# A change to a kernel

A Trainium2 kernel in Tile for eight cores. Each change is traced through the code before it is run; then its result is given, and at the end why.

## The inputs

From the reference program:

~~~python
kernel_name = 'mk_early_fusion_d1_tok_img1024_r4_c20d71'
~~~

The reference program's inputs, by name, type and shape, before any split over the cores:

~~~text
x: bfloat16 [64, 3, 112, 112]
txt: bfloat16 [64, 32, 256]
L0_tok_W1: bfloat16 [768, 256]
L0_tok_b1: bfloat16 [256]
L0_tok_W2: bfloat16 [256, 256]
L0_tok_b2: bfloat16 [256]
L0_attn_w_attn: bfloat16 [768, 256]
L0_attn_w_proj: bfloat16 [256, 256]
L0_ffn_ln1_w: bfloat16 [256]
L0_ffn_ln1_b: bfloat16 [256]
L0_ffn_ln2_w: bfloat16 [256]
L0_ffn_ln2_b: bfloat16 [256]
L0_ffn_attn_gate_w: bfloat16 [256, 8]
L0_ffn_q_w: bfloat16 [8, 256, 128]
L0_ffn_q_b: bfloat16 [8, 128]
L0_ffn_k_w: bfloat16 [256, 128]
L0_ffn_k_b: bfloat16 [128]
L0_ffn_v_w: bfloat16 [256, 128]
L0_ffn_v_b: bfloat16 [128]
L0_ffn_o_w: bfloat16 [8, 128, 256]
L0_ffn_o_b: bfloat16 [8, 256]
L0_ffn_rel_table: bfloat16 [129, 128]
L0_ffn_ff_gate_w: bfloat16 [256, 16]
L0_ffn_ff_w1: bfloat16 [16, 256, 128]
L0_ffn_ff_b1: bfloat16 [16, 128]
L0_ffn_ff_w2: bfloat16 [16, 128, 256]
L0_ffn_ff_b2: bfloat16 [16, 256]
~~~

## The kernel

This version passes the check below.

~~~python
from contextlib import nullcontext
import concourse.bass as bass
import concourse.tile as tile
from concourse import bass_isa, mybir
from concourse.masks import make_identity
BF = mybir.dt.bfloat16
F32 = mybir.dt.float32
AF = mybir.ActivationFunctionType
ALU = mybir.AluOpType
AX = mybir.AxisListType
NI = 8
T = 81
NT = NI * T
D = 256
P = 108
NTILE = NT // P
EPS = 1e-5
SHIFT = 56.0
RC_LO, RC_HI = 1e-36, 1e33
NPE = (5, 10)
ACT_E = (6, 8, 10, 12, 14)
EORD = tuple(range(16))
LAG = 2
PEG = (0, 1, 2, 3)
AHEAD = {("consts", 1): -200}
GRP = (((0, 3),), ((0, 2), (2, 1)))
def input_shard_spec():
    return {
        "x": (("core_a", "core_b", "hbm"), None, None, None),
        "txt": (("core_a", "core_b", "hbm"), None, None),
    }
def kernel(tc: tile.TileContext, ins: dict, outs: list) -> None:
    nc = tc.nc
    out = outs[0]
    W = {k: v for k, v in ins.items()}
    with (
        tc.tile_pool(name="const", bufs=1) as cp,
        tc.tile_pool(name="work", bufs=2) as wp,
        tc.tile_pool(name="psa", bufs=1, space=bass.MemoryType.PSUM) as ppa,
        tc.tile_pool(name="ps2", bufs=2, space=bass.MemoryType.PSUM) as pp2,
        tc.tile_pool(name="ps1", bufs=2, space=bass.MemoryType.PSUM) as pp1,
    ):
        ecm = tc.tile_pool(name="early", bufs=1)
        ep = ecm.__enter__()
        def ps_acc():
            return ppa.tile([128, 1024], F32, name="acc")
        def ps_up():
            return pp2.tile([128, 512], F32, name="up")
        half_now = [1]
        def ps_one(shape, dt=F32):
            return pp1.tile(shape, dt, name="one%d" % half_now[0])
        xs = ep.tile([112, 3, 8, 112], BF, name="xs")
        xap = ins["x"][:, :, :, :].rearrange("b c (gq py) w -> b gq c (py w)", py=8)
        for c in range(3):
            nc.sync.dma_start(out=xs[:, c].rearrange("p a w -> p (a w)"), in_=xap[:, :, c, :])
        nc.scalar.preload_act_table_set("natural_log_exp_and_others")
        w1 = ep.tile([128, 6, D], BF, name="w1")
        nc.sync.dma_start(out=w1[:], in_=W["L0_tok_W1"][:, :].rearrange("(kc p) d -> p kc d", p=128))
        warm = ep.tile([128, 512], BF, name="warm")
        nc.vector.memset(warm[:], 0.0)
        ident = cp.tile([128, 128], BF, name="ident")
        make_identity(nc, ident[:])
        wps = ps_one([128, 512])
        c01 = cp.tile([T, 4, T], BF, name="c01")
        nc.gpsimd.memset(c01[:], 1.0)
        nc.gpsimd.affine_select(out=c01[:], in_=c01[:], pattern=[[0, 4], [1, T]], compare_op=ALU.is_ge, fill=0.0, base=0, channel_multiplier=-1)
        mneg = cp.tile([128, 4, T], BF, name="mneg")
        nc.gpsimd.memset(mneg[:], 0.0)
        nc.gpsimd.affine_select(out=mneg[:T], in_=mneg[:T], pattern=[[0, 4], [1, T]], compare_op=ALU.is_ge, fill=-30000.0, base=0, channel_multiplier=-1)
        kk = ep.tile([T, 1], F32, name="kk")
        nc.gpsimd.iota(kk[:], pattern=[[0, 1]], base=1 - T, channel_multiplier=1, allow_small_or_imprecise_dtypes=True)
        wk = cp.tile([T, 16], F32, name="wk")
        for hd in range(16):
            nc.gpsimd.memset(wk[:, hd:hd + 1], 2.0 ** (-0.5 * (hd + 1)))
        nc.vector.tensor_scalar_mul(wk[:], wk[:], kk[:])
        for k in range(7):
            nc.tensor.matmul(wps[:], warm[:, 0:128], warm[:], start=True, stop=True)
        HORD = [8 * m + 2 * r + par for r in range(4) for m in range(2) for par in range(2)]
        last = nc.scalar.activation(wk[:], wk[:], AF.Exp)
        with tc.issue_after(last.ins):
            tsilu = nc.scalar.preload_act_table_set("silu_and_others")
        vrow = ep.tile([34, 128], BF, name="vrow")
        o = 0
        VOFF = {}
        for nm, n in (("L0_ffn_ln1_w", 2), ("L0_ffn_ln1_b", 2), ("L0_ffn_ln2_w", 2),
                      ("L0_ffn_ln2_b", 2), ("L0_ffn_q_b", 8), ("L0_ffn_k_b", 1), ("L0_ffn_v_b", 1), ("L0_ffn_ff_b1", 16)):
            VOFF[nm] = (o, n)
            o += n
        def load_vec(eng, nm):
            o, n = VOFF[nm]
            a = W[nm]
            eng.dma_start(out=vrow[o:o + n, :], in_=a[:, :] if len(a.shape) == 2 else a[:].rearrange("(n p) -> n p", p=128))
        b1row = ep.tile([2, 128], BF, name="b1row")
        nc.sync.dma_start(out=b1row[:], in_=W["L0_tok_b1"][:].rearrange("(n p) -> n p", p=128))
        w2 = ep.tile([128, 2, D], BF, name="w2")
        nc.sync.dma_start(out=w2[:], in_=W["L0_tok_W2"][:, :].rearrange("(kc p) d -> p kc d", p=128))
        txt = ep.tile([128, 2, D], BF, name="txt")
        nc.sync.dma_start(out=txt[:], in_=ins["txt"][:, :, :].rearrange("(a b) t d -> (b t) a d", a=2))
        b2 = ep.tile([128, D], BF, name="b2")
        nc.vector.memset(b2[:], 0.0)
        nc.sync.dma_start(out=b2[0:1, :], in_=W["L0_tok_b2"][:].rearrange("(o d) -> o d", o=1))
        wa = ep.tile([128, 6, D], BF, name="wa")
        nc.sync.dma_start(out=wa[:], in_=W["L0_attn_w_attn"][:, :].rearrange("(oc p) c -> p oc c", p=128))
        wpn = ep.tile([128, 2, D], BF, name="wpn")
        nc.sync.dma_start(out=wpn[:], in_=W["L0_attn_w_proj"][:, :].rearrange("(oc p) c -> p oc c", p=128))
        for nm in VOFF:
            load_vec(nc.gpsimd, nm)
        kw = cp.tile([128, 2, 128], BF, name="kw")
        nc.sync.dma_start(out=kw[:], in_=W["L0_ffn_k_w"][:, :].rearrange("(c p) h -> p c h", p=128))
        vw = cp.tile([128, 2, 128], BF, name="vw")
        nc.sync.dma_start(out=vw[:], in_=W["L0_ffn_v_w"][:, :].rearrange("(c p) h -> p c h", p=128))
        rt = ep.tile([128, 2, 128], BF, name="rt")
        nc.sync.dma_start(out=rt[:, 0, :], in_=W["L0_ffn_rel_table"][0:128, :])
        nc.sync.dma_start(out=rt[0:1, 1, :], in_=W["L0_ffn_rel_table"][128:129, :])
        agw = cp.tile([128, 2, 8], BF, name="agw")
        nc.sync.dma_start(out=agw[:], in_=W["L0_ffn_attn_gate_w"][:, :].rearrange("(c p) h -> p c h", p=128))
        qw = cp.tile([128, 8, 2, 128], BF, name="qw")
        nc.sync.dma_start(out=qw[:].rearrange("p e c h -> p (e c) h"), in_=W["L0_ffn_q_w"][:, :, :].rearrange("e (c p) h -> p (e c) h", p=128))
        ow = cp.tile([128, 8, D], BF, name="ow")
        nc.sync.dma_start(out=ow[:], in_=W["L0_ffn_o_w"][:, :, :].rearrange("e h d -> h e d"))
        ob = cp.tile([8, D], BF, name="ob")
        nc.sync.dma_start(out=ob[:], in_=W["L0_ffn_o_b"][:, :])
        fgw = cp.tile([128, 2, 16], BF, name="fgw")
        nc.sync.dma_start(out=fgw[:], in_=W["L0_ffn_ff_gate_w"][:, :].rearrange("(c p) h -> p c h", p=128))
        fb2 = cp.tile([16, D], BF, name="fb2")
        nc.sync.dma_start(out=fb2[:], in_=W["L0_ffn_ff_b2"][:, :])
        fw1 = cp.tile([128, 16, 2, 128], BF, name="fw1")
        nc.sync.dma_start(out=fw1[:].rearrange("p e c h -> p (e c) h"), in_=W["L0_ffn_ff_w1"][:, :, :].rearrange("e (c p) h -> p (e c) h", p=128))
        fw2 = cp.tile([128, 16, D], BF, name="fw2")
        nc.sync.dma_start(out=fw2[:], in_=W["L0_ffn_ff_w2"][:, :, :].rearrange("e h d -> h e d"))
        eps_t = cp.tile([128, 1], F32, name="eps_t")
        nc.vector.memset(eps_t[:], EPS)
        eps2_t = cp.tile([128, 1], F32, name="eps2_t")
        nc.vector.memset(eps2_t[:], EPS * EPS)
        shift_t = cp.tile([128, 1], F32, name="shift_t")
        nc.vector.memset(shift_t[:], -SHIFT)
        ones = cp.tile([128, 1], BF, name="ones")
        nc.vector.memset(ones[:], 1.0)
        pm = cp.tile([128, 2], F32, name="pm")
        nc.vector.reduce_sum(
            pm[:].rearrange("p (a o) -> p a o", o=1),
            ident[:].rearrange("p (b a r) -> p a b r", a=2, r=16), axis=AX.XY)
        Sel = ep.tile([128, 4 * T], BF, name="Sel")
        nc.vector.memset(Sel[:], 0.0)
        for i in range(4):
            nc.vector.tensor_copy(Sel[32 * i:32 * i + 32, i * T + 49:(i + 1) * T], ident[32 * i:32 * i + 32, 32 * i:32 * i + 32])
        imask = ep.tile([128, 4, T], BF, name="imask")
        nc.vector.memset(imask[:], 0.0)
        nc.vector.memset(imask[0:1, :, 0:49], 1.0)
        nc.vector.tensor_scalar_mul(pm[:], pm[:], 0.25)
        pT = ep.tile([128, 3, 784], BF, name="pT")
        xr = ep.tile([112, 3, 7, 8, 16], BF, name="xr")
        for c in range(3):
            nc.vector.tensor_copy(xr[:, c], xs[:, c].rearrange("p py (gw px) -> p gw py px", gw=7))
            tp = (ps_up() if c < 2 else ps_acc())[:].bitcast(BF)[:, 0:784].rearrange("p (gw q) -> p gw q", q=112)
            for gw in range(7):
                nc.tensor.transpose(tp[:, gw, :], xr[:, c, gw, :, :].rearrange("p a b -> p (a b)"), ident[:112, :112])
            nc.vector.tensor_copy(pT[:, c], tp.rearrange("p gw q -> p (gw q)"))
        b1T = ep.tile([128, 2], F32, name="b1T")
        tp = ps_one([128, 2], BF)
        nc.tensor.transpose(tp[:], b1row[:], ident[:2, :2])
        nc.vector.tensor_copy(b1T[:], tp[:])
        sT = ep.tile([128, 2, NI, T], BF, name="sT")
        nc.gpsimd.memset(sT[:, :, :, 49:], 0.0)
        half_now[0] = 0
        tps = [ps_one([128, 392]), ps_one([128, 392])]
        half_now[0] = 1
        for kc in range(6):
            for dh in range(2):
                nc.tensor.matmul(tps[dh][:], w1[:, kc, dh * 128:(dh + 1) * 128],
                                 pT[:, kc // 2].rearrange("p (n f) -> p f n", f=2)[:, kc % 2], start=(kc == 0), stop=(kc == 5))
        for b in range(0, NI, 4):
            for dh in range(2):
                with tc.issue_after(tsilu.ins):
                    last = nc.scalar.activation(
                        sT[:, dh, b:b + 4, 0:49].rearrange("p b (gh gw) -> p b gh gw", gw=7),
                        tps[dh][:].rearrange("p (gw b gh) -> p b gh gw", gw=7, b=8)[:, b:b + 4],
                        AF.Silu, bias=b1T[:, dh:dh + 1],
                    )
        with tc.issue_after(last.ins):
            tload = nc.scalar.preload_act_table_set("natural_log_exp_and_others")
        vT = cp.tile([128, 34], F32, name="vT")
        tp = ps_one([128, 34], BF)
        nc.tensor.transpose(tp[:], vrow[:], ident[:34, :34])
        nc.vector.tensor_copy(vT[:], tp[:])
        def vec(nm, i=0):
            return vT[:, VOFF[nm][0] + i:VOFF[nm][0] + i + 1]
        waT = cp.tile([128, 2, 768], BF, name="waT")
        wpT = cp.tile([128, 2, D], BF, name="wpT")
        def weights(_):
            for c in range(2):
                tp = ps_one([128, 768], BF)
                for oc in range(6):
                    nc.tensor.transpose(tp[:, oc * 128:(oc + 1) * 128], wa[:, oc, c * 128:(c + 1) * 128], ident[:])
                nc.scalar.copy(waT[:, c, :], tp[:])
            yield
        def weights2(_):
            tp = ps_one([128, 2, D], BF)
            for c in range(2):
                for oc in range(2):
                    nc.tensor.transpose(tp[:, c, oc * 128:(oc + 1) * 128], wpn[:, oc, c * 128:(c + 1) * 128], ident[:])
            nc.vector.tensor_copy(wpT[:], tp[:])
            yield
        SC = 128.0 ** -0.5
        R = cp.tile([128, 161 + 47], BF, name="R")
        rbe = cp.tile([128, 2], F32, name="rbe")
        vb16 = cp.tile([128, 17], BF, name="vb16")
        nb1 = cp.tile([128, 16], F32, name="nb1")
        def prep(_):
            tp = ps_one([128, 2, 128], BF)
            nc.tensor.transpose(tp[:, 0, :], rt[:, 0, :], ident[:])
            nc.tensor.transpose(tp[:, 1, 0:1], rt[0:1, 1, :], ident[0:1, 0:1])
            nc.vector.tensor_scalar_mul(rbe[:, 0:1], tp[:, 0, 0:1], SC)
            nc.vector.tensor_scalar_mul(rbe[:, 1:2], tp[:, 1, 0:1], SC)
            nc.vector.tensor_scalar_mul(R[:, 16:144], tp[:, 0, :], SC)
            nc.gpsimd.tensor_copy(R[:, 0:16], rbe[:, 0:1].to_broadcast([128, 16]))
            nc.gpsimd.tensor_copy(R[:, 144:208], rbe[:, 1:2].to_broadcast([128, 64]))
            o1 = VOFF["L0_ffn_ff_b1"][0]
            nc.gpsimd.tensor_copy(vb16[:, 0:16], vT[:, o1:o1 + 16])
            nc.gpsimd.tensor_copy(vb16[:, 16:17], vec("L0_ffn_v_b"))
            for e in ACT_E:
                nc.gpsimd.memset(vb16[:, e:e + 1], 0.0)
            nc.gpsimd.tensor_scalar_mul(nb1[:], vT[:, o1:o1 + 16], -1.0)
            yield
        Cm = cp.tile([8, D], BF, name="Cm")
        C2 = cp.tile([16, D], BF, name="C2")
        def consts(_):
            ps = ps_one([128, 2, 24])
            for dc in range(2):
                dsl = slice(dc * 128, (dc + 1) * 128)
                for e in range(8):
                    nc.tensor.matmul(ps[:, dc, e:e + 1], ow[:, e, dsl], vb16[:, 16:17], start=True, stop=True)
                for e in range(16):
                    nc.tensor.matmul(ps[:, dc, 8 + e:9 + e], fw2[:, e, dsl], vb16[:, e:e + 1], start=True, stop=True)
            cs = wp.tile([128, 2, 24], BF, name="cs", bufs=1)
            nc.vector.tensor_copy(cs[:], ps[:])
            yield
            for n, o, dst, add in ((8, 0, Cm, ob), (16, 8, C2, fb2)):
                tp = ps_one([n, 2, 128], BF)
                for dc in range(2):
                    nc.tensor.transpose(tp[:, dc, :], cs[:, dc, o:o + n], ident[:])
                nc.vector.tensor_tensor(dst[:], tp[:].rearrange("p a b -> p (a b)"), add[:], ALU.add)
            yield
        sTf = sT[:].rearrange("p c b t -> p c (b t)")
        h = cp.tile([P, NTILE, D], F32, name="h")
        h1 = cp.tile([P, NTILE, D], F32, name="h1")
        xT = cp.tile([128, 2, NT], BF, name="xT")
        Qm = cp.tile([128, 2, 2, NT], BF, name="Qm")
        kT = cp.tile([128, 2, NT], BF, name="kT")
        Vx = cp.tile([T, NI, 16, 17], BF, name="Vx")
        nc.gpsimd.tensor_copy(Vx[:, :, :, 16], wk[:].rearrange("p (o h) -> p o h", o=1).to_broadcast([T, NI, 16]))
        yT = cp.tile([128, 2, NT], BF, name="yT")
        x1T = cp.tile([128, 2, NT], BF, name="x1T")
        qT = cp.tile([128, 8, NT], BF, name="qT")
        k2T = cp.tile([128, 2, 372], BF, name="k2T")
        nc.gpsimd.memset(k2T[:, :, 324:], 0.0)
        V2 = cp.tile([128, NI, 128], BF, name="V2")
        PT2s = [cp.tile([128, 32 * T + 47], BF, name="PT2%d" % a) for a in range(2)]
        fbfs = [cp.tile([128, 32], BF, name="fbf%d" % a) for a in range(2)]
        G2s = [cp.tile([128, 3, 16], BF, name="G2%d" % a) for a in range(2)]
        for t in (V2, *PT2s, *fbfs, *G2s):
            nc.gpsimd.memset(t[64:128], 0.0)
        PTall = [[cp.tile([T, 16 * T + 47], BF, name="PT%d%d" % (a, k)) for k in range(3)] for a in range(2)]
        for t in PTall[0] + PTall[1]:
            nc.gpsimd.memset(t[:, 16 * T:], 0.0)
        for t in PT2s:
            nc.gpsimd.memset(t[0:64, 32 * T:], 0.0)
        ctT = cp.tile([128, 8, NT], BF, name="ctT")
        gT = cp.tile([8, NT], BF, name="gT")
        x2 = cp.tile([P, NTILE, D], F32, name="x2")
        hx = cp.tile([P, NTILE, D], F32, name="hx")
        x2T = cp.tile([128, 2, NT], BF, name="x2T")
        g2T = cp.tile([16, NT], BF, name="g2T")
        fins = {0: cp.tile([P, 3 * D], BF, name="fin0"), 3: cp.tile([P, 2 * D + 2], BF, name="fin3"), 5: cp.tile([P, D], BF, name="fin5")}
        nc.gpsimd.memset(fins[3][:, 2 * D:], 0.0)
        def bcast(dst, row):
            nc.sync.dma_start(out=dst, in_=row.to_broadcast([128, row.shape[1]]))
        class Norm:
            def __init__(self, ha, nm, sc=1.0, bias=None):
                self.nm, self.sc, self.bias = nm, sc, bias or eps_t
                self.mv = wp.tile([P, 3, 2], F32, name="mv" + nm)
                self.rs = wp.tile([P, 3], F32, name="rs" + nm)
            def tile(self, jj, src):
                st = wp.tile([P, 6], F32, name="st" + self.nm)
                nc.vector.bn_stats(st[:], src)
                nc.vector.bn_aggr(self.mv[:, jj, :], st[:])
                rsqrt(self.rs[:, jj:jj + 1], self.mv[:, jj, 1:2], self.nm, self.sc, self.bias)
        def rsqrt(dst, var, nm, sc=1.0, bias=None):
            ln = wp.tile([P, dst.shape[1]], F32, name="ln" + nm)
            nc.scalar.activation(ln[:], var, AF.Ln, bias=(bias or eps_t)[:P, :], scale=sc)
            nc.scalar.activation(dst, ln[:], AF.Exp, scale=-0.5)
        def to_T(srct, ha, norm, dstT, w=None, b=None, nm=""):
            tp = ps_one([128, 2, 324], BF)
            for jj in range(3):
                xb = wp.tile([P, D], BF, name="xb")
                nc.vector.tensor_scalar(xb[:], srct[:, ha * 3 + jj, :], norm.mv[:, jj, 0:1], norm.rs[:, jj:jj + 1], ALU.subtract, ALU.mult)
                for c in range(2):
                    nc.tensor.transpose(tp[:, c, jj * P:(jj + 1) * P], xb[:, c * 128:(c + 1) * 128], ident[:P, :P])
            sl = slice(ha * 324, (ha + 1) * 324)
            if w is None:
                nc.vector.tensor_copy(dstT[:, :, sl], tp[:])
            else:
                nc.vector.tensor_scalar(dstT[:, 0, sl], tp[:, 0, :], vec(w, 0), vec(b, 0), ALU.mult, ALU.add)
                nc.scalar.activation(dstT[:, 1, sl], tp[:, 1, :], AF.Identity, bias=vec(b, 1), scale=vec(w, 1))
        norms = {}
        def tok_out(ha):
            norms[ha] = Norm(ha, "a")
            for jj in range(3):
                j = ha * 3 + jj
                ps = ps_one([P, D])
                tl = slice(jj * P, (jj + 1) * P)
                nc.tensor.matmul(ps[:], Sel[:, tl], txt[:, ha, :], start=True, stop=False)
                nc.tensor.matmul(ps[:], imask[:].rearrange("o i t -> o (i t)")[:, tl], b2[:], start=False, stop=False)
                for c in range(2):
                    nc.tensor.matmul(ps[:], sTf[:, c, j * P:(j + 1) * P], w2[:, c, :], start=False, stop=(c == 1))
                nc.scalar.copy(h[:, j, :], ps[:])
                norms[ha].tile(jj, ps[:])
                yield
        def attn_qkv(ha):
            to_T(h, ha, norms[ha], xT)
            yield
            sl = slice(ha * 324, (ha + 1) * 324)
            for m in range(2):
                ps = ps_one([128, 324])
                for c in range(2):
                    nc.tensor.matmul(ps[:], waT[:, c, m * 128:(m + 1) * 128], xT[:, c, sl], start=(c == 0), stop=(c == 1))
                nc.scalar.activation(Qm[:, m, 0, sl], ps[:], AF.Copy, scale=pm[:, 0:1])
                nc.vector.tensor_scalar_mul(Qm[:, m, 1, sl], ps[:], pm[:, 1:2])
                ps = ps_up()[:, 0:324] if ha == 0 else ps_one([128, 324])[:]
                for c in range(2):
                    nc.tensor.matmul(ps, waT[:, c, 256 + m * 128:256 + (m + 1) * 128], xT[:, c, sl], start=(c == 0), stop=(c == 1))
                nc.vector.tensor_copy(kT[:, m, sl], ps)
                yield
        def attn_core(ha, safe=False):
            PTs = {}
            def mask_s(S, r):
                if r in PEG:
                    nc.tensor.matmul(S, ident[:], mneg[:].rearrange("p a q -> p (a q)"), start=True, stop=False, skip_group_check=True)
            def mask(PT, r):
                if r in PEG:
                    return
                P4 = PT[:, r * 324:(r + 1) * 324]
                if r == 0:
                    nc.vector.tensor_tensor(P4, P4, c01[:].rearrange("p a q -> p (a q)"), ALU.mult)
                else:
                    P4 = P4.rearrange("p (a q) -> p a q", a=4)
                    nc.gpsimd.affine_select(out=P4, in_=P4, pattern=[[0, 4], [1, T]], compare_op=ALU.is_ge, fill=0.0, base=0, channel_multiplier=-1)
            def exp_bias(r, S, PT):
                for b in range(4):
                    hd = HORD[r * 4 + b]
                    nc.vector.scalar_tensor_tensor(Sf[:, b * T:(b + 1) * T], distm[:], 2.0 ** (-0.5 * (hd + 1)), S[:, b * T:(b + 1) * T],
                                                   ALU.mult, ALU.add)
                exp_safe(PT[:, r * 324:(r + 1) * 324], 324)
            def scores(ii):
                s0 = (ha * 4 + ii) * T
                PT = PTs[ii] = PTall[ha][ii % 3]
                Ss = {2: ps_up(), 3: ps_up()}
                for r in (2, 3):
                    mask_s(Ss[r][:, 0:324], r)
                for m in range(2):
                    for r in (2, 3):
                        nc.tensor.matmul(Ss[r][:T, m * 162:(m + 1) * 162], kT[32 * r:32 * r + 32, m, s0:s0 + T],
                                         Qm[32 * r:32 * r + 32, m, :, s0:s0 + T], start=r not in PEG, stop=r not in PEG or m == 1,
                                         skip_group_check=True)
                for r in (2, 3):
                    if safe:
                        exp_bias(r, Ss[r][:T, 0:324], PT)
                        continue
                    nc.scalar.activation(PT[:, r * 324:(r + 1) * 324], Ss[r][:T, 0:324], AF.Exp)
                    mask(PT, r)
                S2 = ps_acc()
                for r in range(2):
                    mask_s(S2[:, 512 * r:512 * r + 324], r)
                for m in range(2):
                    for r in range(2):
                        o = 512 * r + 162 * m
                        nc.tensor.matmul(S2[:T, o:o + 162], kT[32 * r:32 * r + 32, m, s0:s0 + T],
                                         Qm[32 * r:32 * r + 32, m, :, s0:s0 + T], start=r not in PEG, stop=r not in PEG or m == 1,
                                         skip_group_check=True)
                if safe:
                    for r in range(2):
                        exp_bias(r, S2[:T, 512 * r:512 * r + 324], PT)
                else:
                    nc.scalar.activation(PT[:, 0:648].rearrange("p (a b) -> p a b", a=2),
                                         S2[:T, :].rearrange("p (a b) -> p a b", a=2)[:, :, 0:324], AF.Exp)
                    for r in range(2):
                        mask(PT, r)
            yb = wp.tile([T, 4, 16, 16], BF, name="yb")
            def values(ii):
                i = ha * 4 + ii
                PT = PTs[ii]
                yps = ps_one([128, 16, 17])
                for idx, hd in enumerate(HORD):
                    nc.tensor.matmul(yps[:, hd, :], PT[:, idx * T:idx * T + 128], Vx[:, i, hd, :], start=True, stop=True)
                rc = rcA[:, i, :]
                nc.vector.reciprocal(rc, yps[:T, :, 16])
                nc.vector.tensor_tensor(yb[:, ii], yps[:T, :, 0:16], rc.rearrange("p (a o) -> p a o", o=1).to_broadcast([T, 16, 16]), ALU.mult)
            def vproj(i2):
                ps = ps_one([128, 2, D])
                i0 = ha * 4 + i2 * 2
                for ii in range(2):
                    for c in range(2):
                        nc.tensor.matmul(ps[:T, ii, :], xT[:, c, (i0 + ii) * T:(i0 + ii + 1) * T], waT[:, c, 512:768], start=(c == 0), stop=(c == 1))
                pv = ps[:T].rearrange("p i (hh d) -> p i hh d", d=16)
                if safe:
                    nc.scalar.copy(Vx[:, i0:i0 + 2, :, 0:16], pv)
                    nc.vector.memset(Vx[:, i0:i0 + 2, :, 16:17], 1.0)
                else:
                    nc.vector.tensor_tensor(Vx[:, i0:i0 + 2, :, 0:16], pv,
                                            wk[:].rearrange("p (o h e) -> p o h e", o=1, e=1).to_broadcast([T, 2, 16, 16]), ALU.mult)
            scores(0)
            yield
            for ii in range(4):
                if ii < 3:
                    scores(ii + 1)
                    yield
                if ii < 2:
                    vproj(ii)
                    yield
                values(ii)
                yield
            tp = ps_one([128, 2, 4, 82], BF)
            for ii in range(4):
                for c in range(2):
                    nc.tensor.transpose(tp[:, c, ii, 0:T], yb[:, ii].rearrange("p a b -> p (a b)")[:, c * 128:(c + 1) * 128], ident[:T, :T])
            sl = slice(ha * 324, (ha + 1) * 324)
            nc.scalar.copy(yT[:, :, sl].rearrange("p c (i t) -> p c i t", t=T), tp[:, :, :, 0:T])
            norms[ha] = Norm(ha, "b", 1.0 + EPS, eps2_t)
            for jj in range(3):
                j = ha * 3 + jj
                ps = ps_one([P, D])
                for c in range(2):
                    nc.tensor.matmul(ps[:], yT[:, c, j * P:(j + 1) * P], wpT[:, c, :], start=(c == 0), stop=(c == 1))
                nc.vector.tensor_tensor(h1[:, j, :], ps[:], h[:, j, :], ALU.add)
                norms[ha].tile(jj, h1[:, j, :])
            yield
        def topk_gates(lg, n, a, E_, G, nm):
            m8 = wp.tile([n, a, 8], F32, name="m8" + nm)
            for k in range(a):
                nc.vector.max(out=m8[:, k, :], in_=lg[:, k, :])
            d = wp.tile([n, a, E_], F32, name="d" + nm)
            nc.vector.tensor_tensor(d[:], lg, m8[:, :, 0:1].to_broadcast([n, a, E_]), ALU.subtract)
            nc.scalar.activation(d[:], d[:], AF.Exp)
            mk = wp.tile([n, a, E_], F32, name="mk" + nm)
            nc.vector.tensor_tensor(mk[:], lg, m8[:, :, 1:2].to_broadcast([n, a, E_]), ALU.is_ge)
            nc.vector.tensor_tensor(mk[:], mk[:], d[:], ALU.mult)
            s = wp.tile([n, a], F32, name="s" + nm)
            nc.vector.reduce_sum(s[:], mk[:], axis=AX.X)
            nc.vector.reciprocal(s[:], s[:])
            nc.vector.tensor_tensor(G, mk[:], s[:].rearrange("p (a o) -> p a o", o=1).to_broadcast([n, a, E_]), ALU.mult)
        Gs = {}
        def moa_qkv(ha):
            mv = norms[ha].mv
            to_T(h1, ha, norms[ha], x1T, "L0_ffn_ln1_w", "L0_ffn_ln1_b")
            r1 = wp.tile([P, 3], F32, name="r1")
            rsqrt(r1[:], mv[:, :, 1], "b1")
            for jj in range(3):
                j = ha * 3 + jj
                nc.gpsimd.tensor_scalar(x2[:, j, :], h1[:, j, :], mv[:, jj, 0:1], r1[:, jj:jj + 1], ALU.subtract, ALU.mult)
            yield
            sl = slice(ha * 324, (ha + 1) * 324)
            ps = ps_one([128, 324])
            for c in range(2):
                nc.tensor.matmul(ps[:], kw[:, c, :], x1T[:, c, sl], start=(c == 0), stop=(c == 1))
            km = wp.tile([128, 4], F32, name="km")
            nc.vector.reduce_sum(km[:], ps[:].rearrange("p (i t) -> p i t", t=T), axis=AX.X)
            nc.vector.tensor_scalar_mul(km[:], km[:], -SC / T)
            nc.vector.scalar_tensor_tensor(k2T[:, ha, 0:324].rearrange("p (i t) -> p i t", t=T), ps[:].rearrange("p (i t) -> p i t", t=T), SC,
                                           km[:].rearrange("p (i o) -> p i o", o=1).to_broadcast([128, 4, T]), ALU.mult, ALU.add)
            yield
            for e in range(8):
                ps = ps_one([128, 324])
                for c in range(2):
                    nc.tensor.matmul(ps[:], qw[:, e, c, :], x1T[:, c, sl], start=(c == 0), stop=(c == 1))
                if e % 4 != 1:
                    nc.scalar.activation(qT[:, e, sl], ps[:], AF.Identity, bias=vec("L0_ffn_q_b", e))
                else:
                    nc.vector.tensor_scalar_add(qT[:, e, sl], ps[:], vec("L0_ffn_q_b", e))
                if e % 2:
                    yield
            lg = ps_one([128, 4, 8])
            for ii in range(4):
                i = ha * 4 + ii
                for c in range(2):
                    nc.tensor.matmul(lg[:T, ii, :], x1T[:, c, i * T:(i + 1) * T], agw[:, c, :], start=(c == 0), stop=(c == 1))
            G = Gs[ha] = wp.tile([T, 4, 8], F32, name="G")
            topk_gates(lg[:T], T, 4, 8, G[:], "g1")
            ps = ps_one([128, 4, 128])
            for ii in range(4):
                i = ha * 4 + ii
                for c in range(2):
                    nc.tensor.matmul(ps[:T, ii, :], x1T[:, c, i * T:(i + 1) * T], vw[:, c, :], start=(c == 0), stop=(c == 1))
            nc.scalar.copy(V2[:T, ha * 4:ha * 4 + 4, :], ps[:T])
            yield
        QB = [(0, 14), (14, 14), (28, 14), (42, 13), (55, 13), (68, 13)]
        def moa_core(ha, safe=False):
            G = Gs[ha]
            PT2 = PT2s[ha]
            qv = qT[:].rearrange("p e (i t) -> p e i t", t=T)
            sl = slice(ha * 324, (ha + 1) * 324)
            for q0, nb in QB:
                S = ps_one([128, 512])
                Sv = S[:, 0:32 * nb].rearrange("p (i e q) -> p i e q", i=4, e=8)
                for ii in range(4):
                    i = ha * 4 + ii
                    nc.tensor.matmul(Sv[:, ii], k2T[:, ha, ii * T:ii * T + 128], qv[:, :, i, q0:q0 + nb],
                                     start=(ii == 0), stop=False, skip_group_check=True)
                for q in range(nb):
                    st = 80 - (q0 + q)
                    nc.tensor.matmul(Sv[:, :, :, q], R[:, st:st + 128],
                                     qv[:, :, ha * 4:ha * 4 + 4, q0 + q].rearrange("p e i -> p i e"),
                                     start=False, stop=(q == nb - 1), skip_group_check=True)
                PTv = PT2[:T, 0:32 * T].rearrange("p (g q) -> p g q", q=T)[:, :, q0:q0 + nb]
                if safe:
                    nc.vector.tensor_copy(Sf[:, 0:32 * nb], S[:T, 0:32 * nb])
                    exp_safe(PTv, 32 * nb, lambda a: a.rearrange("p (g q) -> p g q", q=nb))
                else:
                    nc.scalar.activation(PTv, S[:T, 0:32 * nb].rearrange("p (g q) -> p g q", q=nb), AF.Exp, bias=shift_t[:T, :])
                yield
            sm = ps_one([128, 32])
            for j in range(32):
                nc.tensor.matmul(sm[:, j:j + 1], PT2[:, j * T:j * T + 128], ones[:], start=True, stop=True)
            nc.vector.reciprocal(rcB[:, ha, :], sm[:T, :])
            fbf = fbfs[ha]
            nc.vector.tensor_tensor(fbf[:T], rcB[:, ha, :], G[:].rearrange("p a e -> p (a e)"), ALU.mult)
            Gb = wp.tile([T, 4, 8], BF, name="Gb")
            nc.vector.tensor_copy(Gb[:], G[:])
            gtp = ps_one([8, 4, 82], BF)
            for ii in range(4):
                nc.tensor.transpose(gtp[:, ii, 0:T], Gb[:, ii, :], ident[:T, :T])
            nc.vector.tensor_copy(gT[:, sl].rearrange("p (i t) -> p i t", t=T), gtp[:, :, 0:T])
            yield
            for ii in range(4):
                i = ha * 4 + ii
                for g in range(2):
                    cx = ps_one([128, 324])
                    nc.tensor.matmul(cx[:], V2[:, i, :], PT2[:, (ii * 8 + g * 4) * T:(ii * 8 + g * 4 + 4) * T], start=True, stop=True)
                    fb = ps_up()
                    for b in range(4):
                        nc.tensor.matmul(fb[:, b * T:(b + 1) * T], fbf[:, ii * 8 + g * 4 + b:ii * 8 + g * 4 + b + 1].to_broadcast([128, 128]),
                                         ident[:, :T], start=True, stop=True)
                    fs = wp.tile([128, 324], BF, name="fs")
                    nc.scalar.copy(fs[:], fb[:, 0:324])
                    nc.vector.tensor_tensor(
                        ctT[:, g * 4:g * 4 + 4, i * T:(i + 1) * T],
                        cx[:].rearrange("p (e q) -> p e q", e=4),
                        fs[:].rearrange("p (e q) -> p e q", e=4), ALU.mult)
                yield
            norms[ha] = Norm(ha, "c")
            for jj in range(3):
                j = ha * 3 + jj
                ps = ps_one([P, D])
                tsl = slice(j * P, (j + 1) * P)
                nc.tensor.matmul(ps[:], gT[:, tsl], Cm[:], start=True, stop=False)
                for e in range(8):
                    nc.tensor.matmul(ps[:], ctT[:, e, tsl], ow[:, e, :], start=False, stop=(e == 7))
                nc.vector.tensor_tensor(x2[:, j, :], ps[:], x2[:, j, :], ALU.add)
                norms[ha].tile(jj, x2[:, j, :])
                nc.gpsimd.tensor_tensor(hx[:, j, :], x2[:, j, :], h1[:, j, :], ALU.add)
                yield
        def exp_safe(dst, n, view=lambda a: a):
            nc.gpsimd.partition_all_reduce(Mx[:, 0:n], Sf[:, 0:n], T, bass_isa.ReduceOp.max)
            nc.vector.tensor_tensor(Sf[:, 0:n], Sf[:, 0:n], Mx[:, 0:n], ALU.subtract)
            nc.vector.tensor_scalar_max(Sf[:, 0:n], Sf[:, 0:n], -150.0)
            nc.scalar.activation(dst, view(Sf[:, 0:n]), AF.Exp)
        gbcs = {}
        gbps = {}
        rows = [nc.dram_tensor("row%d" % a, [1, 16 * 324], BF)[:, :] for a in range(2)]
        def moe_gate(ha):
            to_T(x2, ha, norms[ha], x2T, "L0_ffn_ln2_w", "L0_ffn_ln2_b")
            sl = slice(ha * 324, (ha + 1) * 324)
            lg = ps_one([P, 3, 16])
            for jj in range(3):
                j = ha * 3 + jj
                for c in range(2):
                    nc.tensor.matmul(lg[:, jj, :], x2T[:, c, j * P:(j + 1) * P], fgw[:, c, :], start=(c == 0), stop=(c == 1))
            G2 = G2s[ha]
            topk_gates(lg[:], P, 3, 16, G2[:P], "g2")
            gtp = ps_one([16, 324], BF)
            for jj in range(3):
                nc.tensor.transpose(gtp[:, jj * P:(jj + 1) * P], G2[:P, jj, :], ident[:P, :P])
            nc.vector.tensor_copy(g2T[:, sl], gtp[:])
            grow = rows[ha]
            nc.sync.dma_start(out=grow, in_=g2T[:, sl])
            gbc = gbcs[ha] = wp.tile([128, 11, 324], BF, name="gbc")
            for e0, e1 in ((5, 8), (8, 12), (12, 16)) if ha == 0 else ((10, 16),):
                bcast(gbc[:, e0 - NPE[ha]:e1 - NPE[ha], :].rearrange("p e t -> p (e t)"), grow[:, e0 * 324:e1 * 324])
            for e in range(NPE[ha]):
                gb = ps_one([128, 324])
                for jj in range(3):
                    nc.tensor.matmul(gb[:, jj * P:(jj + 1) * P], G2[:, jj, e:e + 1].to_broadcast([128, 128]), ident[:, :P],
                                     start=True, stop=True)
                gp = gbps[ha, e] = wp.tile([128, 324], BF, name="gbp%d" % e, bufs=2 if e < 5 else 1)
                nc.scalar.copy(gp[:], gb[:])
            yield
        def moe(ha):
            gbc = gbcs[ha]
            banks = (0, -1)
            for t0, nt in GRP[ha]:
                acc = ps_acc() if ha == 0 else pp1.tile([128, 512], F32, name="one1")
                def av(jj):
                    return acc[:P, jj * D:(jj + 1) * D]
                h0, s0 = t0 * P, ha * 324 + t0 * P
                n = nt * P
                hTs = {}
                def up(e):
                    k = e % len(banks)
                    ps = (ps_up() if banks[k] < 0 else pp1.tile([128, 512], F32, name="one%d" % banks[k]))[:, 0:n]
                    for c in range(2):
                        nc.tensor.matmul(ps, fw1[:, e, c, :], x2T[:, c, s0:s0 + n], start=(c == 0), stop=(c == 1))
                    gate = gbps[ha, e][:, h0:h0 + n] if e < NPE[ha] else gbc[:, e - NPE[ha], h0:h0 + n]
                    hT = hTs[e] = wp.tile([128, 324], BF, name="hT", bufs=4)
                    if e in ACT_E:
                        hr = wp.tile([128, 324], BF, name="hr", bufs=4)
                        nc.scalar.activation(hr[:, 0:n], ps, AF.Relu, bias=vec("L0_ffn_ff_b1", e))
                        (nc.gpsimd if nt > 1 else nc.vector).tensor_tensor(hT[:, 0:n], hr[:, 0:n], gate, ALU.mult)
                    else:
                        nc.vector.scalar_tensor_tensor(hT[:, 0:n], ps, nb1[:, e:e + 1], gate, ALU.max, ALU.mult)
                def down(e):
                    for jj in range(nt):
                        nc.tensor.matmul(av(jj), hTs[e][:, jj * P:(jj + 1) * P], fw2[:, e, :], start=False, stop=(e == 15),
                                         skip_group_check=True)
                for jj in range(nt):
                    nc.tensor.matmul(av(jj), g2T[:, s0 + jj * P:s0 + (jj + 1) * P], C2[:], start=(jj % 2 == 0), stop=False,
                                     skip_group_check=True)
                for k in range(16 + LAG):
                    if k < 16:
                        up(EORD[k])
                    if k >= LAG:
                        down(EORD[k - LAG])
                    yield
                for jj in range(nt):
                    j = ha * 3 + t0 + jj
                    nc.vector.tensor_tensor(fins[ha * 3 + t0][:, jj * D:(jj + 1) * D], av(jj), hx[:, j, :], ALU.add)
                send((ha * 3 + t0, nt))
                yield
        flags = []
        ets = {}
        def check_sums():
            ok = wp.tile([T, 192], F32, name="ok")
            nc.vector.tensor_scalar(ok[:], rcs[:], RC_LO, None, ALU.is_gt)
            nc.vector.scalar_tensor_tensor(ok[:], rcs[:], RC_HI, ok[:], ALU.is_lt, ALU.mult)
            mn = wp.tile([T, 1], F32, name="mn")
            nc.vector.tensor_reduce(mn[:], ok[:], axis=AX.X, op=ALU.min)
            fl = fins[3][:, 2 * D:2 * D + 1]
            nc.vector.tensor_scalar(fl[:T], mn[:], -1.0, 1.0, ALU.mult, ALU.add)
        def global_flag():
            et = ets[3]
            sm = cp.tile([P, 1], F32, name="fsm")
            nc.vector.tensor_reduce(sm[:], et[:, :, 2 * D], axis=AX.X, op=ALU.add)
            smb = cp.tile([P, 1], BF, name="fsmb")
            nc.vector.tensor_copy(smb[:], sm[:])
            ps = ps_up()
            nc.tensor.matmul(ps[0:1, 0:1], smb[:], ones[:P, :], start=True, stop=True)
            fi = cp.tile([1, 1], mybir.dt.int32, name="fi")
            nc.vector.tensor_copy(fi[:], ps[0:1, 0:1])
            return nc.values_load(fi[:], min_val=0, max_val=8 * P)
        def send(*pieces):
            for j0, nj in pieces:
                if j0 not in ets:
                    ets[j0] = lp.tile([P, 8, fins[j0].shape[1]], BF, name="every%d" % j0)
            with tc.collective(replica_groups=[list(range(8))], shared_outs=[ets[j0][:] for j0, _ in pieces], sems=len(pieces)) as cc:
                for (j0, _), recv in zip(pieces, cc.sems):
                    cc.remote_dma_broadcast_einops(ets[j0][:], fins[j0][:], remote_sem=recv, repeat="R p f -> S p R f")
                for (j0, _), recv in zip(pieces, cc.sems):
                    cc.wait_inc(recv, 16, acquire=[ets[j0][:]])
            ov = out[:, :, :].rearrange("b t d -> (b t) d").rearrange("(r j p) d -> p r j d", r=8, p=P)
            for j0, nj in pieces:
                for jj in range(nj):
                    nc.sync.dma_start(out=ov[:, :, j0 + jj, :], in_=ets[j0][:, :, jj * D:(jj + 1) * D])
        def steps(fn, ha, **kw):
            g = fn(ha, **kw)
            done = False
            while not done:
                ahead = AHEAD.get((fn.__name__, ha), 0)
                with nc.named_scope("%s%d" % (fn.__name__, ha)), tc.high_priority(ahead) if ahead else nullcontext():
                    half_now[0] = ha
                    try:
                        next(g)
                    except StopIteration:
                        done = True
                if not done:
                    yield
        def run(*gens):
            gens = list(gens)
            while gens:
                for g in list(gens):
                    try:
                        next(g)
                    except StopIteration:
                        gens.remove(g)
        def seq(*pairs):
            for fn, ha in pairs:
                yield from steps(fn, ha)
        def later(n, g):
            for _ in range(n):
                yield
            yield from g
        rcs = cp.tile([T, 192], F32, name="rcs")
        rcA = rcs[:, 0:128].rearrange("p (i h) -> p i h", h=16)
        rcB = rcs[:, 128:192].rearrange("p (a h) -> p a h", h=32)
        run(seq((tok_out, 0), (weights, 1), (tok_out, 1), (weights2, 1)))
        half = (attn_core, moa_qkv, moa_core, moe_gate)
        run(seq(*[(f, 0) for f in (attn_qkv,) + half]), later(3, seq(*[(f, 1) for f in (attn_qkv, prep, consts) + half])))
        ecm.__exit__(None, None, None)
        lcm = tc.tile_pool(name="late", bufs=1, reuse_waits="tile")
        lp = lcm.__enter__()
        check_sums()
        run(steps(moe, 0), later(15, steps(moe, 1)))
        bad = global_flag()
        with tc.If(bad > 0):
            scr = wp.tile([128, 11, 324], BF, name="gbc")[:].rearrange("p e t -> p (e t)").bitcast(F32)[:T]
            Sf, Mx = scr[:, 0:512], scr[:, 512:1024]
            distm = cp.tile([T, T], F32, name="distm")
            nc.gpsimd.iota(distm[:], pattern=[[-1, T]], base=0, channel_multiplier=1, allow_small_or_imprecise_dtypes=True)
            nc.gpsimd.affine_select(out=distm[:], in_=distm[:], pattern=[[1, T]], compare_op=ALU.is_ge, fill=-1e30, base=0, channel_multiplier=-1)
            for ha in range(2):
                run(steps(attn_core, ha, safe=True))
                run(steps(moa_qkv, ha))
                run(steps(moa_core, ha, safe=True))
                run(steps(moe_gate, ha))
                run(steps(moe, ha))
        lcm.__exit__(None, None, None)
~~~

## The check

Each version is built for the chip and then run in the instruction-level simulator with its race detector on. The run must end, and the outputs must be finite and agree with the reference within bounds. A version can fail by a data race, a semaphore race, a deadlock, NaN or inf, wrong values, a read of memory that it has not written, or a refusal by the build. The simulator fills memory that was never written with NaN and refuses most reads of bytes that still belong to an earlier tile. Tile gives a tile its slot at its first write; tiles of one tag take their slots in the order in which the code first writes them, while other ready work may be reordered; a deadlock over slots is found when the kernel is built.

## Change 1, to the kernel above

~~~diff
--- before.py
+++ after.py
@@ -390,6 +390,8 @@
                 i = ha * 4 + ii
                 PT = PTs[ii]
                 yps = ps_one([128, 16, 17])
+                for _ in range(1):
+                    nc.tensor.matmul(yps[:].rearrange("p a b -> p (a b)"), ident[:], warm[:, 0:272], start=True, stop=True)
                 for idx, hd in enumerate(HORD):
                     nc.tensor.matmul(yps[:, hd, :], PT[:, idx * T:idx * T + 128], Vx[:, i, hd, :], start=True, stop=True)
                 rc = rcA[:, i, :]
~~~

### Trace

1. The diff has one hunk, in `values` inside `attn_core`. After `yps = ps_one([128, 16, 17])` it adds a one-trip loop with one TensorE matmul: stationary `ident[:]` (bf16, pool `const`), moving `warm[:, 0:272]` (bf16, pool `early`), output all of `yps` (PSUM, tag `one0` or `one1`), start and stop both true. No new tile, tag or semaphore is named.

2. Shape and operand legality. `yps` holds 16*17 = 272 fp32, which is 1088 bytes of a 2048-byte bank. `rearrange("p a b -> p (a b)")` is contiguous. K is 128 for both operands, M is 128, and N is 272, below 512. Both operands are bf16 in SBUF and the output is PSUM. This closes.

3. Does the filler alter a value? It writes ident.T @ 0 = 0 to all 272 columns. The head loop then writes `yps[:, hd, :]` for every entry of `HORD`: trip 0 gives hd 0, trip 1 hd 1, trip 2 hd 8, a middle trip (r=2, m=0, par=0) hd 4, the last hd 15. All 16 heads occur once, each with `start=True`. The Trainium skill's PSUM page says a `first_mm` matmul overwrites its elements and clears only bits elsewhere, and no head accumulates. The result is unchanged. The earlier and later writers of these bytes are all on TensorE, where the skill states that matmuls complete in program order, so no bank conflict is added among these writers.

4. Is `warm` written before the first read? `nc.vector.memset(warm[:], 0.0)` covers all 512 columns, and it is already read by the seven warm-up matmuls on `wps`. For ha=0, ii=0..3 and ha=1, ii=0..3 of the normal pass, the reads come before `ecm.__exit__`, so the tile is live. These eight reads close.

5. Is `attn_core` traced anywhere else? It is: `run(steps(attn_core, ha, safe=True))` inside `with tc.If(bad > 0):`, for ha 0 and 1. `values` has no test of `safe`, so eight more reads of `warm` are recorded there. They come after `ecm.__exit__(None, None, None)` and after pool `late` opens with `reuse_waits="tile"`. The If body is recorded at build whatever `bad` turns out to be.

6. Which other operands of the safe path come from `early`? `ident`, `waT`, `wpT`, `xT`, `Vx`, `kT`, `Qm` and the biases in `vT` are all in `cp`; `xs`, `w1`, `Sel`, `txt`, `sT`, `rt` are not used there. So `warm` is the only `early` tile whose last accessor now lies inside the If.

7. Who takes those bytes? `early` in declaration order begins with `xs` (3*8*112*2 = 5376 bytes) and `w1` (3072), so `warm` would sit near 8448 to 9472. `late` holds `every0` (8*768*2 = 12288), `every3` (8*514*2 = 8224) and `every5` (4096), 24608 bytes in all, in the area `early` gave back. On that layout `every0` covers `warm`. The exact placement is not printed.

8. Following the slot waits: a tile's release depends on all its accessors. `warm` is therefore released only after the safe-path matmuls. The first write of `every0`, in `send((0, 3))` of the normal `moe(0)`, needs those bytes and so waits for that release. The If is a discrete unit, and its own `moe` calls `send` again; with `j0` already in `ets`, it writes and reads the same `ets[0]`, so it must follow the first write. First write of `every0` waits for `warm`'s release, which waits for the If, which waits for that first write.

9. Does the cycle need `every0` exactly? If `every3` covers `warm`, `global_flag` reads `ets[3]` to form `bad`, which the If needs; if `every5` does, the safe `send((5, 1))` writes it again. Any of the three closes the same cycle. With `bufs=1` there is no spare slot.

10. Could the branch not being taken save it? No: the slot order is settled while the kernel is built, before `bad` exists. The remaining alternatives are a builder check refusing use of a closed pool's tile, or a placement that leaves `warm` uncovered.

11. Weighing: the arithmetic and PSUM use are harmless, and the normal-pass reads are sound. The fault is the read of `warm` in the safe branch after its pool has been handed to `late`. The forecast is a slot deadlock found at build; a plain refusal by the builder ranks second.

Verdict before the run: it deadlocks (chance of passing: 8 in 100).

### Result

The version deadlocked.

~~~text
concourse.bass_interp.DeadlockException: Deadlock detected!
Core 0, ins I-2063, BassTilePoolBoundary (release boundary of pool early) from kernel.py::707 deadlocked waiting for instruction I-2748, InstMatmult from kernel.py::394 to complete in instruction I-2063
Core 0, ins I-2063, BassTilePoolBoundary (release boundary of pool early) from kernel.py::707 deadlocked waiting for instruction I-3843, InstMatmult from kernel.py::394 to complete in instruction I-2063
Core 0, ins I-2063, BassTilePoolBoundary (release boundary of pool early) fr
~~~

## Trying a fix

Steps 5 and 8 found the late reads. In the message, cut off, I-2063, the release boundary of pool early, waits for the filler InstMatmult at kernel.py::394 (I-2748, I-3843), traced after it. The filler needs a source in `const`; `mneg` is written, finite and adds no bytes.

~~~diff
--- before.py
+++ after.py
@@ -392,5 +392,5 @@
                 yps = ps_one([128, 16, 17])
                 for _ in range(1):
-                    nc.tensor.matmul(yps[:].rearrange("p a b -> p (a b)"), ident[:], warm[:, 0:272], start=True, stop=True)
+                    nc.tensor.matmul(yps[:].rearrange("p a b -> p (a b)"), ident[:], mneg[:].rearrange("p a q -> p (a q)")[:, 0:272], start=True, stop=True)
                 for idx, hd in enumerate(HORD):
                     nc.tensor.matmul(yps[:, hd, :], PT[:, idx * T:idx * T + 128], Vx[:, i, hd, :], start=True, stop=True)
~~~

`mneg` lives in `cp` to the end, so no matmul inside the If reads an `early` tile. It holds 4*81 = 324 columns on 128 partitions, all set by the memset, and `mask_s` already reads it on both paths. The filler writes only 0 or -30000, which the 16 head matmuls overwrite. No space is added; the remaining risk is a second fault hidden by the deadlock. Chance of passing: 93 in 100.

The patched version passed the check.

The run confirms that reading `mneg` instead of `warm` removes the deadlock and keeps the outputs within bounds; the patched version was not run on a chip. The patch cures the fault for the check and keeps every filler. The forecast's "only 0 or -30000" is false: bf16 steps by 128 there, so the fill is -29952, overwritten all the same. Skipping the filler under `safe` would be another mend, untested, and gives up those copies.

## Why change 1 failed

The deciding rule, shown by the message, is that a pool's release waits for every accessor of its tiles. The way back is not in the printed part of the message and is read from the code: `lp` opens with `reuse_waits="tile"`, `send` writes its tiles, on the layout of step 7 `every0` on the bytes of `warm`, and the safe pass inside the If sends into `ets[0]` again, so the If needs that first write. Before change 1, `warm` was read only by the seven early matmuls, well before the release.

On a chip. The build stops while the instructions are being ordered, so no program exists and nothing reaches a chip.

The trace in hindsight. Step 5 decided it, and step 6 picked the right tile; both hold. Step 7 is a guess about placement, as its last sentence admits, and step 8's wait of `every0` for `warm` rests on it. The message names the pool's release boundary as the waiter instead of a tile of `late`, so the printed wait needs no overlap with a particular tile. For the same reason, under a placement that leaves `warm` uncovered the boundary would still wait for the late matmuls. The result settles step 10's doubt about a refusal: the late use was not refused but ended as a deadlock. The patched version passed with the filler still traced in both passes, which bears out step 11's view that the arithmetic and the PSUM use are harmless. The byte sums 9472 and 24608 recount correctly.

To carry over. When a change adds a read of a tile inside a helper, list every call of that helper, including those recorded in an If branch, and check that the tile's pool is still open at the last one.
